# Chunked delta-rule attention layer followed by a grouped top-k expert layer

A Trainium2 kernel in raw Bass, and a series of changes to it. Each change is traced through the code, then its result is given.

The first part walks the sequence in eight steps of 128 tokens for two batches, and each step's recurrence in four chunks of 32 tokens. The tensor engine interleaves the recurrence in `core`, which alternates between the PSUM banks `ps_c[0]` and `ps_c[1]`, with routing and with projection, output-projection and shared-expert jobs that share a ring of six PSUM banks. The scalar and vector engines empty those banks, and per-bank `filled` and `freed` counts admit each reader and each next job; other semaphores, such as `state_ready`, `resid_ready` and `o_out`, count chunks or steps. The second part gathers token rows for each of 32 experts, runs the expert products and scatter-adds the weighted rows into two DRAM buffers. A closing pass adds the two buffers, normalises the sum and adds the residual.

## The inputs

The reference program's inputs, by name, type and shape:

~~~text
L0_attn_x: float32 [2, 1024, 512]
L0_attn_Wq: float32 [512, 512]
L0_attn_Wk: float32 [512, 512]
L0_attn_Wv: float32 [512, 512]
L0_attn_Wb: float32 [512, 16]
L0_attn_Wo: float32 [512, 512]
L0_attn_conv_q: float32 [4]
L0_attn_conv_k: float32 [4]
L0_attn_conv_v: float32 [4]
L0_attn_onorm_w: float32 [32]
L0_ffn_router_w: float32 [32, 512]
L0_ffn_e_bias: float32 [32]
L0_ffn_W_gate: float32 [32, 512, 256]
L0_ffn_W_up: float32 [32, 512, 256]
L0_ffn_W_down: float32 [32, 256, 512]
L0_ffn_shared_gate: float32 [512, 512]
L0_ffn_shared_up: float32 [512, 512]
L0_ffn_shared_down: float32 [512, 512]
~~~

## The kernel

This version passes the check below. Parts that the changes do not touch are left out, as marked.

~~~python
from contextlib import ExitStack
import concourse.bass as bass
from concourse import mybir
F32 = mybir.dt.float32
BF16 = mybir.dt.bfloat16
I32 = mybir.dt.int32
U32 = mybir.dt.uint32
ALU = mybir.AluOpType
ACT = mybir.ActivationFunctionType
AX_X = mybir.AxisListType.X
P = 128
B, SEQ, D = 2, 1024, 512
H, DK = 16, 32
TT = 128
STEPS = SEQ // TT
KT = D // P
CT = H * DK // P
HT = P // DK
CH = 32
HB = CH // 2
J = TT // CH
COLS = B * TT
I8 = CT * B
G = I8 * J
TAPS = 4
HALO = TAPS - 1
NE, EI = 32, 256
NG, EG = 8, 4
TOPG, TOPK = 3, 4
SCALE = 2.5
NT = B * STEPS
NTOK = B * SEQ
CAP = -(-5 * NTOK // (4 * NE))
FF = 512
FT = FF // P
LN_EPS, L2_EPS, RMS_EPS = 1e-5, 1e-6, 1e-5
SMALL = 1 + HT + 4
RING = 6
PIECES = dict(X=1, H=1, O=1, G=4, P=12, W=8, E=8, F=8, V=4, Y=4)
BANKS = dict(X=2, H=2, O=2, G=4, P=6, W=2, E=2, F=2, V=1, Y=1)
FILL = ["BXRWW", "WWW", "WWW", "PP", "GPP", "GFF", "GFF", "GFF", "FFPP", "HPP", "PP", "VVVV", "YYYY", "PP", "", "EEEEOEEEE"]
FILLS = {0: ["BGGGGXPPPPPPPPPPPP"],
# ... lines 43 to 78 left out
JOBS = all_jobs()
class Ring:
    def __init__(self, banks, filled, freed):
        self.banks, self.filled, self.freed = banks, filled, freed
    def bank(self, *job):
        return self.banks[JOBS[job] % RING]
    def wait_free(self, pe, *job):
        if JOBS[job] >= RING:
            pe.wait_ge(self.freed[JOBS[job] % RING], JOBS[job] // RING)
    def wait_full(self, eng, *job):
        eng.wait_ge(self.filled[JOBS[job] % RING], JOBS[job] // RING + 1)
    def full(self, *job):
        return self.filled[JOBS[job] % RING]
    def free(self, *job):
        return self.freed[JOBS[job] % RING]
def step_part(nc, ctx, dram, shared):
    def sb(name, shape, dt=F32):
        return ctx.enter_context(nc.sbuf_tensor(name, shape, dt))
    def sem(name):
        return ctx.enter_context(nc.semaphore(name))
# ... lines 99 to 157 left out
    ROUTED = 2
    MT = ROUTED * B
# ... lines 160 to 177 left out
    banks = [ctx.enter_context(nc.psum_tensor(f"bank{n}", [P, 512], F32)) for n in range(8)]
# ... lines 179 to 239 left out
    def quad(n):
        return slice(DK * n, DK * n + DK)
    block = ctx.enter_context(nc.Block())
    @block.sync
    def _(sp):
        sp.dma_start(x_in[:, :, :], x[:, 0:TT, :].rearrange("b p d -> p b d")).then_inc(x_loaded, 16)
        sp.dma_start(wqkv[:, 1, :, :], Wk.rearrange("(k p) n -> p k n", p=P)).then_inc(proj_in[1], 16)
        for n, w in ((1, conv_k), (0, conv_q), (2, conv_v)):
            sp.dma_start(taps[:, n, :], w.rearrange("(o n) -> o n", o=1).to_broadcast([P, TAPS])).then_inc(taps_in, 16)
        for n, w in ((0, Wq), (2, Wv)):
            sp.dma_start(wqkv[:, n, :, :], w.rearrange("(k p) n -> p k n", p=P)).then_inc(proj_in[n], 16)
        sp.dma_start(wb[:, :, :], Wb.rearrange("(k p) n -> p k n", p=P)).then_inc(wb_in, 16)
        small = [(ebias[:, :], e_bias.rearrange("(o n) -> o n", o=1).to_broadcast([P, NE]))]
# ... lines 253 to 257 left out
        def load_x(s):
            sp.wait_ge(xnT_ready, 2 * s)
            sp.dma_start(x_in[:, :, :], x.rearrange("b (t p) d -> t p b d", p=TT)[s]).then_inc(x_loaded, 16)
        def load_residual(s):
            sp.dma_start(x_res[:, :, :], x.rearrange("b (t p) d -> t p b d", p=TT)[s]).then_inc(xres_loaded, 16)
# ... lines 263 to 266 left out
        def shared_out(s):
            sp.wait_ge(acc_ready, s + 1)
            sp.dma_start(acc_d[0:NTOK, :].rearrange("(b t p) d -> t p b d", p=TT, b=B)[s], acc_sb[:, :, :]).then_inc(acc_out, 16)
        load_x(1)
        for dst, src in ((wo, Wo), (sg_w, s_gate), (su_w, s_up), (sd_w, s_down)):
            sp.dma_start(dst[:, :, :], src.rearrange("(k p) n -> p k n", p=P)).then_inc(weights_in, 16)
        for dst, src in small:
            sp.dma_start(dst, src).then_inc(small_in, 16)
        sp.wait_ge(consts, 1)
        sp.dma_start(h_d[NTOK:NTOK + CAP, :], acc_sb[0:CAP, 0, :]).then_inc(acc_out, 16)
# ... lines 277 to 307 left out
    def _(pool):
        g = nc.gpsimd
        g.memset(eps_ln[:, :], LN_EPS)
        g.memset(ident[:, :], 0.0).then_inc(first_go, 1)
        pool.wait_ge(first_go, 1)
        g.affine_select(out=ident[:, :], in_=ident[:, :], compare_op=ALU.not_equal, fill=1.0,
# ... lines 314 to 342 left out
        for kt in range(KT):
            ins = g.tensor_copy(wb_h[:, kt, :].rearrange("p (a c) -> p a c", c=CT), wb[:, kt, :].rearrange("p (c a) -> p a c", c=CT))
        ins.then_inc(heads_ready, 1)
    @block.tensor
    def _(pe):
        te = nc.tensor
        def turn_x(s):
            pe.wait_ge(xn_ready, s + 1)
            for n in range(2):
                ring.wait_free(pe, "X", s, n)
                bank = ring.bank("X", s, n)
                for k in range(2):
                    for b in range(B):
                        kt = 2 * n + k
                        m = te.transpose(bank[:, k * COLS + b * TT:k * COLS + (b + 1) * TT], x_in[:, b, kt * P:(kt + 1) * P], ident[:, :])
                m.then_inc(ring.full("X", s, n), 1)
        def betas(s):
            pe.wait_ge(heads_ready, 1)
            pe.wait_ge(xnT_ready, 2 * (s + 1))
            if s > 1:
                pe.wait_ge(o_out, J * (s - 1))
            for kt in range(KT):
                m = te.matmul(ps_c[1][0:H, COLS:2 * COLS], wb_h[:, kt, :], xnT[:, kt, :], start=(kt == 0), stop=(kt == KT - 1))
            m.then_inc(beta_done, 1)
        def project(s, n, c):
            w, half = (1, 0, 2)[n // 2], n % 2
            if c == 0:
                pe.wait_ge(xnT_ready, 2 * (s + 1))
                pe.wait_ge(proj_in[w], 16)
                ring.wait_free(pe, "P", s, n)
            bank = ring.bank("P", s, n)
            ct = 2 * half + c
            for kt in range(KT):
                m = te.matmul(bank[:, c * COLS:(c + 1) * COLS], wqkv[:, w, kt, ct * P:(ct + 1) * P], xnT[:, kt, :],
                              start=(kt == 0), stop=(kt == KT - 1))
            if c == 1:
                m.then_inc(ring.full("P", s, n), 1)
        def gram(s, j):
            kq = kqs[s % 2]
            if s == STEPS - 1 and j == 0:
                ring.wait_free(pe, "G", s, j)
                stay_awake_in(ring.bank("G", s, j), 5)
            pe.wait_ge(kq_ready, 2 * (s + 1))
            ring.wait_free(pe, "G", s, j)
            bank = ring.bank("G", s, j)
            for i in range(I8):
                for hh in range(HT):
                    m = te.matmul(bank[quad(hh), i * 64:(i + 1) * 64], kq[quad(hh), i * J + j, 0, :], kq[quad(hh), i * J + j, :, :].rearrange("p a c -> p (a c)"),
                                  start=True, stop=True)
            m.then_inc(ring.full("G", s, j), 1)
        def core(s, fill):
            kq, gram_q = kqs[s % 2], 1 + s % 2
            for j in range(J):
                now, here, aside = state[j % 2], ps_c[j % 2], ps_c[(j + 1) % 2]
                if j == 0:
                    pe.wait_ge(kq_ready, 2 * (s + 1))
                if s == STEPS - 2 and j == J - 1:
                    ring.wait_free(pe, "Y", STEPS - 4, 0)
                    stay_awake_in(ring.bank("Y", STEPS - 4, 0), 6)
                if J * s + j > 0:
                    pe.wait_ge(state_ready, J * s + j)
                for i in range(I8):
                    for hh in range(HT):
                        m = te.matmul(here[quad(hh), i * 64:(i + 1) * 64], now[quad(hh), i, :], kq[quad(hh), i * J + j, :, :].rearrange("p a c -> p (a c)"),
                                      start=(i == 0), stop=False, skip_group_check=True)
                m.then_inc(ks_done, 1)
                fill(4 * j)
                if j == 0:
                    pe.wait_ge(beta_ready, min(s + 2, STEPS))
                    if s >= 2:
                        pe.wait_ge(score_ready, s - 1)
                    pe.wait_ge(inv_ready, s + 1)
                if J * s + j > 0:
                    pe.wait_ge(o_out, J * s + j)
                if s == STEPS - 2 and j == 2:
                    stay_awake_in(aside, 3)
                pe.wait_ge(resid_ready, J * s + j + 1)
                for i in range(I8):
                    for hh in range(HT):
                        m = te.matmul(aside[quad(hh), i * DK:(i + 1) * DK], invT[quad(hh), i * J + j, :], resid[quad(hh), i, :], start=True, stop=True)
                m.then_inc(solved, 1)
                fill(4 * j + 1)
                pe.wait_ge(unew_ready, J * s + j + 1)
                if J * s + j < J * STEPS - 1:
                    for i in range(I8):
                        for hh in range(HT):
                            m = te.matmul(aside[quad(hh), i * DK:(i + 1) * DK], k_tok[quad(hh), i * J + j, :], unew[quad(hh), i, :], start=True, stop=True)
                    m.then_inc(ds_done, 1)
                fill(4 * j + 2)
                for i in range(I8):
                    for hh in range(HT):
                        m = te.matmul(here[quad(hh), i * 64 + DK:(i + 1) * 64], unew[quad(hh), i, :], grams[quad(hh), gram_q, i * J + j, :],
                                      start=False, stop=(i == I8 - 1), skip_group_check=True)
                m.then_inc(o_done, 1)
                fill(4 * j + 3)
        def stay_awake_in(bank, count):
            for n in range(count):
                te.matmul(bank[:, COLS:2 * COLS], ident[:, :], wqkv[:, 0, n % KT, 0:COLS], start=True, stop=True, skip_group_check=True)
        def stay_awake(count):
            for n in range(count):
                te.matmul(ps_c[0][:, :], ident[:, :], wo[:, n % CT, :], start=True, stop=True)
        def output_squares(s):
            pe.wait_ge(sums_ready, s + 1)
            for half in range(2):
                ring.wait_free(pe, "O", s, half)
                bank = ring.bank("O", s, half)
                for c in range(2):
                    cols = slice((2 * half + c) * COLS, (2 * half + c + 1) * COLS)
                    m = te.matmul(bank[:, c * COLS:(c + 1) * COLS], headsm[:, :], o_r[:, cols], start=True, stop=True)
                m.then_inc(ring.full("O", s, half), 1)
        def out_proj(s, b, ct):
            if ct == 0:
                pe.wait_ge(on_ready, s + 1)
                pe.wait_ge(wo_scaled, 1)
                ring.wait_free(pe, "W", s, b)
            bank = ring.bank("W", s, b)
            m = te.matmul(bank[:, :], o_ch[:, ct * B + b, :], wo[:, ct, :], start=(ct == 0), stop=(ct == CT - 1))
            if ct == CT - 1:
                m.then_inc(ring.full("W", s, b), 1)
        def turn_h(s):
            if s == STEPS - 1:
                stay_awake(4)
            pe.wait_ge(h_ready, s + 1)
            for n in range(2):
                ring.wait_free(pe, "H", s, n)
                bank = ring.bank("H", s, n)
                for k in range(2):
                    for b in range(B):
                        kt = 2 * n + k
                        m = te.transpose(bank[:, k * COLS + b * TT:k * COLS + (b + 1) * TT], h[:, b, kt * P:(kt + 1) * P], ident[:, :])
                m.then_inc(ring.full("H", s, n), 1)
        def router(s):
            pe.wait_ge(small_in, 16 * SMALL)
            pe.wait_ge(hT_ready, 2 * (s + 1))
            pe.wait_ge(beta_ready, min(s + 4, STEPS))
            pe.wait_ge(o_out, J * min(s + 2, STEPS))
            for b in range(B):
                for kt in range(KT):
                    m = te.matmul(ps_c[1][:, b * P:(b + 1) * P], hT[:, kt, b * TT:(b + 1) * TT], wr[:, kt, :], start=(kt == 0), stop=(kt == KT - 1))
            m.then_inc(score_done, 1)
        def shared_up(s, section, a, q):
            half, w = "EF".index(section), (sg_w, su_w)[a]
            if q == 0:
                pe.wait_ge(weights_in, 16 * 4)
                pe.wait_ge(hT_ready, 2 * (s + 1))
                ring.wait_free(pe, section, s, a)
# ... lines 489 to 506 left out
            def fill(at):
                for c, step, n in slots[at]:
                    if c == "B":
                        betas(step)
                    elif c in "Rr":
                        router(step)
                    elif c == "X":
                        turn_x(step)
                    elif c == "H":
                        turn_h(step)
                    elif c == "O":
                        output_squares(step)
                    elif c == "G":
                        gram(step, n)
                    elif c == "P":
                        project(step, n // 2, n % 2)
                    elif c == "W":
                        out_proj(step, n // CT, n % CT)
                    elif c in "EF":
                        shared_up(step, c, n // 4, n % 4)
                    elif c in "VY":
                        shared_down(step, c, n)
# ... lines 529 to 541 left out
    def _(act):
# ... lines 543 to 545 left out
        def link(ins):
            Steps.count += 1
            ins.then_inc(act_step, 1)
            act.wait_ge(act_step, Steps.count)
        def end_steps():
            act.sem_clear(act_step)
            Steps.count = 0
        def rstd(n, s):
            act.wait_ge(stats_ready[n], s + 1)
            link(sc_e.activation(rs[:, n, :], mv[:, n, :, 1], ACT.Ln, bias=eps_ln[:, 0:1]))
            sc_e.activation(rs[:, n, :], rs[:, n, :], ACT.Exp, scale=-0.5).then_inc(rs_ready[n], 1)
        def sigmoid(dst, src, done=None):
            link(sc_e.activation(dst, src, ACT.Exp, scale=-1.0))
            link(sc_e.activation(dst, dst, ACT.Ln, bias=1.0))
            return sc_e.activation(dst, dst, ACT.Exp, scale=-1.0)
        def release(*job):
            act.sem_inc(ring.free(*job), 1)
# ... lines 563 to 597 left out
        def square_q(s):
            act.wait_ge(kq_ready, 2 * (s + 1))
            sc_e.activation(q_sq[:, :].rearrange("p (g c) -> p g c", c=CH), kqs[s % 2][:, :, 1, :], ACT.Square).then_inc(qsq_ready, 1)
# ... lines 601 to 604 left out
        def take_new(s, j):
            act.wait_ge(solved, J * s + j + 1)
            sc_e.activation(unew[:, :, :], ps_c[(j + 1) % 2][:, 0:256].rearrange("p (i d) -> p i d", d=DK), ACT.Copy).then_inc(unew_ready, 1)
# ... lines 608 to 611 left out
        def square_output():
            sc_e.activation(o_r[:, :], o_ch[:, :, :].rearrange("p i t -> p (i t)"), ACT.Square).then_inc(osq_ready, 1)
# ... lines 614 to 677 left out
        key_norms(0)
        act.wait_ge(small_in, 16 * SMALL)
        act.wait_ge(weights_in, 16 * 4)
        for ct in range(CT):
            last = sc_e.activation(wo[:, ct, :], wo[:, ct, :], ACT.Copy, scale=onw[:, 0:1])
        last.then_inc(wo_scaled, 1)
        for n in range(BANKS["P"]):
            if n == 4:
# ... lines 686 to 765 left out
    def _(dve):
# ... lines 767 to 769 left out
        def link(ins):
            Steps.count += 1
            ins.then_inc(dve_step, 1)
            dve.wait_ge(dve_step, Steps.count)
        def end_steps():
            dve.sem_clear(dve_step)
            Steps.count = 0
        def flat(ap):
            return ap.rearrange("p i t -> p (i t)")
# ... lines 779 to 785 left out
        def first_moments(s):
            dve.wait_ge(x_loaded, 16 * (s + 1))
            moments(0, s, [x_in[:, b, :] for b in range(B)])
        def first_scale(s):
            dve.wait_ge(rs_ready[0], s + 1)
            for b in range(B):
                last = v.tensor_scalar(x_in[:, b, :], x_in[:, b, :], mv[:, 0, b, 0:1], rs[:, 0, b:b + 1], ALU.subtract, ALU.mult)
            last.then_inc(xn_ready, 1)
        def first_norm(s):
            first_moments(s)
            first_scale(s)
        def conv(a, w, s):
            conv_begin(w, s)
            conv_end(w, s)
        def tap(w, n):
            out = cv[:, w, :, :]
            link(v.scalar_tensor_tensor(out=out, in0=pre[:, w, :, n:n + TT], scalar=taps[:, w, n:n + 1], in1=out, op0=ALU.mult, op1=ALU.add))
        def conv_begin(w, s):
            dve.wait_ge(pre_ready[w], s + 1)
            tap(w, 0)
# ... lines 806 to 810 left out
        def halo(w, s):
            link(v.tensor_copy(pre[:, w, :, 0:HALO], pre[:, w, :, TT:TT + HALO]))
            dve.sem_inc(halo_done, 1)
# ... lines 814 to 828 left out
        def silu_v(s):
            dve.wait_ge(sig_ready[2], s + 1)
            link(v.tensor_tensor(flat(cv[:, 2, :, :]), flat(cv[:, 2, :, :]), sig[:, 2, :], ALU.mult))
        def turn_v(s):
            link(v.transpose(v_toks[s % 2][:, :, :], flat(cv[:, 2, :, :]).rearrange("p (g c) -> p g c", c=CH)))
            dve.sem_inc(v_turned, 1)
        def turn_k(s):
            link(v.transpose(k_tok[:, :, :], kqs[s % 2][:, :, 0, :]))
# ... lines 837 to 842 left out
        def problems():
            link(v.transpose(inv, grams[:, 0, :, :].rearrange("p g c -> p c g")))
# ... lines 845 to 854 left out
        def column_weights():
            halves = weight[:, :].rearrange("p (a o k) -> p a o k", a=2, o=1)
            link(v.tensor_tensor(inv_diag, inv_diag, halves.to_broadcast([P, 2, HB, HB]), ALU.mult))
# ... lines 858 to 869 left out
        def turn_first():
            link(v.tensor_copy(first_cols, inv[:, 0:HB, 0:HB].rearrange("p j c -> p c j")))
# ... lines 872 to 876 left out
        def below_times_first(n):
            c0, nc_, j0 = ((0, 8, 0), (8, 8, 8))[n]
            product(mid_cols[:, c0:c0 + nc_, :], first_cols[:, c0:c0 + nc_, j0:HB], inv[:, HB:CH, j0:HB], nc_, HB, HB - j0)
        def second_times(n):
            r0, nr, nj = ((0, 8, 8), (8, 8, 16))[n]
            product(inv[:, HB + r0:HB + r0 + nr, 0:HB], inv[:, HB + r0:HB + r0 + nr, HB:HB + nj], mid_cols[:, :, 0:nj], nr, HB, nj)
        def inverse_by_token():
            link(v.transpose(invT[:, :, :].rearrange("p g c -> p c g"), inv))
            dve.sem_inc(inv_ready, 1)
        def hidden_gate(s, half):
            gate = "EF"[half], s, 0
            out = sh_h[:, 2 * half:2 * half + 2, :].rearrange("p f c -> p (f c)")
            dve.wait_ge(gate_sig, 2 * s + half + 1)
            link(v.tensor_tensor(out, ring.bank(*gate)[:, :], out, ALU.mult))
            dve.sem_inc(ring.free(*gate), 1)
        def hidden_up(s, half):
            up = "EF"[half], s, 1
            out = sh_h[:, 2 * half:2 * half + 2, :].rearrange("p f c -> p (f c)")
            ring.wait_full(dve, *up)
            link(v.tensor_tensor(out, ring.bank(*up)[:, :], out, ALU.mult))
            dve.sem_inc(ring.free(*up), 1)
            if half == 1:
                dve.sem_inc(hid_ready, 1)
        def residual(s, j):
            dve.wait_ge(ks_done, J * s + j + 1)
            link(v.transpose(resid[:, :, :], ps_c[j % 2][:, :].rearrange("p (i a c) -> p i a c", a=2, c=CH)[:, :, 0, :]))
            v.tensor_tensor(resid[:, :, :], resid[:, :, :], v_toks[s % 2][:, :, :].rearrange("p (i j) d -> p j i d", j=J)[:, j], ALU.subtract).then_inc(resid_ready, 1)
        def next_state(s, j):
            now, new = state[j % 2], state[(j + 1) % 2]
            dve.wait_ge(ds_done, J * s + j + 1)
            v.tensor_tensor(new[:, :, :], now[:, :, :], ps_c[(j + 1) % 2][:, 0:256].rearrange("p (i d) -> p i d", d=DK), ALU.add).then_inc(state_ready, 1)
        def output_sums(s):
            dve.wait_ge(qsq_ready, s + 1)
            dve.wait_ge(osq_ready, s + 1)
            v.scalar_tensor_tensor(out=o_r[:, :], in0=q_sq[:, :], scalar=RMS_EPS * DK * DK, in1=o_r[:, :], op0=ALU.mult, op1=ALU.add).then_inc(sums_ready, 1)
        def scale_output(s):
            dve.wait_ge(onorm_ready, s + 1)
            v.tensor_tensor(flat(o_ch[:, :, :]), flat(o_ch[:, :, :]), o_r[:, :], ALU.mult).then_inc(on_ready, 1)
        def rows_moments(s):
            for b in range(B):
                ring.wait_full(dve, "W", s, b)
            moments(1, s, [ring.bank("W", s, b)[:, :] for b in range(B)])
        def mean_shift(n, s):
            dve.wait_ge(rs_ready[n], s + 1)
            v.scalar_tensor_tensor(out=shift[:, n, :], in0=mv[:, n, :, 0], scalar=-1.0, in1=rs[:, n, :], op0=ALU.mult, op1=ALU.mult).then_inc(shift_ready[n], 1)
        def rows_residual(s):
            dve.wait_ge(y_scaled, s + 1)
            dve.wait_ge(xres_loaded, 16 * (s + 1))
            link(v.tensor_tensor(x2[:, :, :], x2[:, :, :], x_res[:, :, :], ALU.add))
            moments(2, s, [x2[:, b, :] for b in range(B)])
        def one_hot(dst, index, iota, n, m, count, width):
            t = hot[:, 0:m * count * width].rearrange("p (m k e) -> p m k e", m=m, k=count)
            link(v.tensor_tensor(t, iota[:, :].rearrange("p (a b e) -> p a b e", a=1, b=1).to_broadcast([P, m, count, width]),
                                 index[:, 0:m, n, 0:count].rearrange("p m (k o) -> p m k o", o=1).to_broadcast([P, m, count, width]), ALU.is_equal))
            link(v.tensor_reduce(dst[:, 0:m, :], t.rearrange("p m k e -> p m e k"), AX_X, ALU.add))
        def route_scores(s, n=1):
            m = n * B
            dve.wait_ge(score_ready, s + n)
            link(v.tensor_tensor(sc[:, 0:m, :], score[:, s:s + n, :, :].rearrange("p s b e -> p (s b) e"),
                                 ebias[:, :].rearrange("p (o e) -> p o e", o=1).to_broadcast([P, m, NE]), ALU.add))
            four = sc[:, 0:m, :].rearrange("p m (g e) -> p m g e", e=EG)
            hi, lo, both, rest = (grp[:, a, 0:m] for a in range(4))
            v.tensor_tensor(hi, four[:, :, :, 0:2], four[:, :, :, 2:4], ALU.max)
            link(v.tensor_tensor(lo, four[:, :, :, 0:2], four[:, :, :, 2:4], ALU.min))
            v.tensor_tensor(both[:, :, :, 0], hi[:, :, :, 0], hi[:, :, :, 1], ALU.max)
            v.tensor_tensor(both[:, :, :, 1], hi[:, :, :, 0], hi[:, :, :, 1], ALU.min)
            link(v.tensor_tensor(rest[:, :, :, 0], lo[:, :, :, 0], lo[:, :, :, 1], ALU.max))
            link(v.tensor_tensor(rest[:, :, :, 1], both[:, :, :, 1], rest[:, :, :, 0], ALU.max))
            link(v.tensor_tensor(gs[:, 0:m, :], both[:, :, :, 0], rest[:, :, :, 1], ALU.add))
        def best(src, a, m):
# ... lines 947 to 950 left out
            link(v.tensor_copy(topf[:, 0:m, a, :], topi[:, 0:m, a, :]))
        def route_groups(s, n=1):
            m = n * B
            best(gs, 0, m)
            one_hot(gmask, topf, iota_g, 0, m, TOPG, NG)
            link(v.tensor_tensor(masked[:, 0:m, :].rearrange("p m (g e) -> p m g e", e=EG), sc[:, 0:m, :].rearrange("p m (g e) -> p m g e", e=EG),
                                 gmask[:, 0:m, :].rearrange("p m (g o) -> p m g o", o=1).to_broadcast([P, m, NG, EG]), ALU.mult))
        def route_best(s, n=1):
            best(masked, 1, n * B)
        def route_weights(s, n=1):
            m = n * B
            def by_step(t):
                return t[:, :, s:s + n, :].rearrange("p b s e -> p s b e")
            def tiles(t, width):
                return t.rearrange("p (s b) e -> p s b e", b=B)[:, :, :, 0:width]
            one_hot(picked, topf, iota_e, 1, m, TOPK, NE)
            link(v.tensor_tensor(weigh[:, 0:m, :], picked[:, 0:m, :], score[:, s:s + n, :, :].rearrange("p s b e -> p (s b) e"), ALU.mult))
            link(v.tensor_reduce(wsum[:, 0:m], weigh[:, 0:m, :], AX_X, ALU.add))
            link(v.tensor_scalar(wsum[:, 0:m], wsum[:, 0:m], 1e-20, None, ALU.add))
            link(v.reciprocal(wsum[:, 0:m], wsum[:, 0:m]))
            link(v.scalar_tensor_tensor(out=weigh[:, 0:m, :], in0=weigh[:, 0:m, :], scalar=SCALE,
                                        in1=wsum[:, 0:m].rearrange("p (m o) -> p m o", o=1).to_broadcast([P, m, NE]), op0=ALU.mult, op1=ALU.mult))
            hots = hot[:, 0:m * TOPK * NE].rearrange("p (s b k) -> p s b k", s=n, b=B)
            v.tensor_copy(by_step(pick_of[:, :, :, :].rearrange("p (b t) k e -> p b t (k e)", b=B)), hots)
            v.tensor_copy(by_step(route_m), tiles(picked[:, 0:m, :], NE))
            parts = [by_step(w_part[:, a, :, :].rearrange("p (b t) e -> p b t e", b=B)) for a in range(3)]
            link(v.tensor_copy(parts[0], tiles(weigh[:, 0:m, :], NE)))
            link(v.tensor_tensor(tiles(left[:, 0:m, :], NE), tiles(weigh[:, 0:m, :], NE), parts[0], ALU.subtract))
            link(v.tensor_copy(parts[1], tiles(left[:, 0:m, :], NE)))
            link(v.tensor_tensor(tiles(left[:, 0:m, :], NE), tiles(left[:, 0:m, :], NE), parts[1], ALU.subtract))
            link(v.tensor_copy(parts[2], tiles(left[:, 0:m, :], NE)))
# ... lines 982 to 990 left out
        conv_half(1, 0, 1)
        halo(0, 0)
        turn_k(0)
        first_scale(1)
        silu_kq(1, 0, 0)
        conv_begin(2, 0)
        conv_end(2, 0)
        for j in range(J):
            masks(0, j)
        problems()
        row_weights(0)
        inverse_diagonal(range(1, 8))
        silu_v(0)
        turn_v(0)
        inverse_diagonal(range(8, HB - 1))
        column_weights()
        turn_first()
        for n in range(2):
            below_times_first(n)
        first_norm(2)
        scale_v(0)
        for n in range(2):
            second_times(n)
        inverse_by_token()
        end_steps()
        def body(s):
            core, last, old = s - 1, s - 2, s - 3
            new = s < STEPS
            residual(core, 0)
            if new:
                conv(0, 1, s)
                conv(1, 0, s)
            if s == STEPS:
                route_scores(0, 2)
                route_groups(0, 2)
            next_state(core, 0)
            if new:
                silu_kq(0, 1, s)
                conv_begin(2, s)
                silu_kq(1, 0, s)
            if last >= 0:
                rows_moments(last)
                mean_shift(1, last)
            residual(core, 1)
            if new:
                conv_end(2, s)
            if last >= 0:
                rows_residual(last)
            if new:
                masks(s, 0)
            if s == STEPS:
                route_best(0, 2)
            next_state(core, 1)
            if new:
                masks(s, 1)
            if last >= 0:
                mean_shift(2, last)
            if new:
                masks(s, 2)
                masks(s, 3)
                problems()
                silu_v(s)
                turn_v(s)
            residual(core, 2)
            if old >= 0:
                hidden_gate(old, 1)
            if new:
                row_weights(s)
            if old >= 0:
                hidden_up(old, 1)
            if s == STEPS:
                route_weights(0, 2)
            if new:
                inverse_diagonal(range(1, 8))
                scale_v(s)
                inverse_diagonal(range(8, HB - 1))
            next_state(core, 2)
            if new:
                column_weights()
                turn_first()
            if s + 2 < STEPS:
                first_moments(s + 2)
            residual(core, 3)
            if s == STEPS:
                route_scores(2, 2)
                route_groups(2, 2)
            if new:
                below_times_first(0)
            if s + 2 < STEPS:
                first_scale(s + 2)
            if new:
                below_times_first(1)
            if s < STEPS:
                next_state(core, 3)
            if new:
                turn_k(s)
            output_sums(core)
            if s == STEPS:
                route_best(2, 2)
                route_weights(2, 2)
            if new:
                second_times(0)
            if last >= 0 and s < STEPS:
                hidden_gate(last, 0)
            if new:
                second_times(1)
            scale_output(core)
            if s == STEPS:
                hidden_gate(last, 0)
                route_scores(4, 2)
                route_groups(4, 2)
            if last >= 0 and s < STEPS:
                hidden_up(last, 0)
            if new:
                inverse_by_token()
            end_steps()
        for s in range(1, STEPS + 1):
            body(s)
        route_best(4, 2)
        rows_moments(STEPS - 1)
        mean_shift(1, STEPS - 1)
        hidden_up(STEPS - 2, 0)
        route_scores(6)
        route_groups(6)
        hidden_gate(STEPS - 2, 1)
        rows_residual(STEPS - 1)
        hidden_up(STEPS - 2, 1)
        mean_shift(2, STEPS - 1)
        route_weights(4, 2)
        route_best(6)
        route_weights(6)
        route_scores(7)
        route_groups(7)
        route_best(7)
        route_weights(7)
        hidden_gate(STEPS - 1, 0)
        hidden_up(STEPS - 1, 0)
def expert_part(nc, ctx, dram, shared):
    def sb(name, shape, dt=F32):
        return ctx.enter_context(nc.sbuf_tensor(name, shape, dt))
    def sem(name):
        return ctx.enter_context(nc.semaphore(name))
    W_gate, W_up, W_down, x2_d, h_d, acc_d, side_d, out = dram
    wring, ident, eps, iota_e = shared["wring"], shared["ident"], shared["eps_ln"], shared["iota_e"]
    before, ones, slots_i, spare, tile_1, token = (shared[n] for n in ("before", "ones", "slots_i", "spare", "tile_1", "token"))
    route_m, pick_of, w_part = shared["route_m"], shared["pick_of"], shared["w_part"]
    ffn_w, late = shared["ffn_w"], shared["late"]
    FACTS = 5
    QT = NT // 4
    SLOTS = 8
    TURNS_E = NE // SLOTS
    XG = 8
    FIRST = 4
    ZQ = 4
    ZR = STEPS // ZQ
# ... lines 1146 to 1149 left out
    EARLY = (0, 1, 2, 6, 7)
# ... lines 1151 to 1181 left out
    ps_x = [ctx.enter_context(nc.psum_tensor(f"ps_x{q}", [P, 512], F32)) for q in range(2)]
    ps_g = [ctx.enter_context(nc.psum_tensor(f"ps_g{q}", [P, 512], F32)) for q in range(2)]
    ps_y = [ctx.enter_context(nc.psum_tensor(f"ps_y{q}", [P, 512], F32)) for q in range(2)]
    ps_p = ctx.enter_context(nc.psum_tensor("ps_p", [P, 512], F32))
    ps_t = ctx.enter_context(nc.psum_tensor("ps_t", [P, 512], F32))
# ... lines 1187 to 1232 left out
    def over_experts(eng, step, done=0):
# ... lines 1234 to 1238 left out
        for q in range(SLOTS):
            step(NE - SLOTS + q, q)
    def since(eng, semaphore, e, count, each=1):
        if not (isinstance(e, int) and count <= 0):
            eng.wait_ge(semaphore, each * count)
    def to_side(e, q):
        return q % 2 == 1
    def wait_added(eng, e, q):
        if to_side(e, q):
            eng.wait_ge(added_side, 16 * (e // 2 + 1) if isinstance(e, int) else 8 * (e - q) + 16 * (q // 2 + 1))
        else:
            eng.wait_ge(added, 16 * (e // 2 + 1) if isinstance(e, int) else 8 * (e - q) + 16 * (q // 2 + 1))
    @block.sync
    def _(sp):
        def load(e, q):
# ... lines 1254 to 1256 left out
            sp.dma_start(w_down[q], W_down.rearrange("e (k p) d -> e p k d", p=P)[e]).then_inc(w_in[q], 16)
            if isinstance(e, int) and e >= NE - SLOTS:
                sp.dma_start(r_all[:, 2 * q:2 * q + 2, :], x2_d.rearrange("(p t) d -> p t d", p=P)[:, 2 * q:2 * q + 2, :]).then_inc(r_in, 16)
        for q in EARLY:
# ... lines 1261 to 1269 left out
        load(5, 5)
        over_experts(sp, load, SLOTS)
        sp.wait_ge(y_done, NE)
        wait_added(sp, NE - 2, SLOTS - 2)
        for n in range(2):
            sp.dma_start(other_in[n], acc_t[n]).then_inc(acc_in[n], 16)
        wait_added(sp, NE - 1, SLOTS - 1)
        for n in range(STEPS):
            sp.dma_start(tile_in[n], side_t[n]).then_inc(side_in[n], 16)
            if n + 2 < STEPS:
                sp.dma_start(other_in[n + 2], acc_t[n + 2]).then_inc(acc_in[n + 2], 16)
        for n in range(STEPS):
            sp.wait_ge(z_first, n + 1)
            sp.dma_start(out_t[n], tile_in[n]).then_inc(z_out, 16)
        sp.wait_ge(z_out, 16 * STEPS)
    @block.gpsimd
    def _(pool):
        g = nc.gpsimd
        for q in range(2):
            ins = g.memset(xgT[q][:, :, :], 0.0)
        ins.then_inc(padded, 1)
        def gather(e, q):
            since(pool, turned, e, e - XG + 1)
            g.tensor_copy(gidx[q % XG][0:CAP, :], row_i[0:CAP, bass.ds(e, 1)]).then_inc(gidx_ready, 1)
            pool.wait_ge(gidx_ready, e + 1)
            pool.sem_inc(pool_passed, 1)
            g.indirect_dma_start(out=xg[q % XG][0:CAP, :], out_offset=None, in_=h_d[:, :],
                                 in_offset=bass.IndirectOffsetOnAxis(ap=gidx[q % XG][0:CAP, 0:1], axis=0)).then_inc(gathered[q % XG], 16)
        def scatter_rows(e, q):
            g.tensor_copy(sidx[q % 4][0:CAP, :], row_i[0:CAP, bass.ds(e, 1)]).then_inc(sidx_ready, 1)
        def scatter(e, q):
            if not (isinstance(e, int) and e == NE - 1):
                scatter_rows(e, q)
            if isinstance(e, int) and e == NE - 2:
                scatter_rows(NE - 1, SLOTS - 1)
            pool.wait_ge(sidx_ready, e + 1)
            pool.wait_ge(ys_ready, e + 1)
            if isinstance(e, int) and e == 0:
                pool.wait_ge(ffn_stored, 16)
            rows = side_d if to_side(e, q) else acc_d
            done = added_side if to_side(e, q) else added
            if not (isinstance(e, int) and e < 2):
                wait_added(pool, e - 2, (q - 2) % SLOTS)
            pool.sem_inc(pool_passed, 1)
            g.indirect_dma_start(out=rows[:, :], out_offset=bass.IndirectOffsetOnAxis(ap=sidx[q % 4][0:CAP, 0:1], axis=0),
                                 in_=ys[q % 4][0:CAP, :], in_offset=None, compute_op=ALU.add).then_inc(done, 16)
        AHEAD = 5
        def step(e, q):
            gather(e, q)
            if not (isinstance(e, int) and e < AHEAD):
                scatter(e - AHEAD, (q - AHEAD) % SLOTS)
        pool.wait_ge(rows_ready, 1)
        over_experts(pool, step)
        for e in range(NE - AHEAD, NE):
            scatter(e, e % SLOTS)
        for n in range(STEPS):
            pool.wait_ge(side_in[n], 16)
            pool.wait_ge(acc_in[n], 16)
            g.tensor_tensor(tile_in[n], tile_in[n], other_in[n], ALU.add).then_inc(z_in, 1)
    @block.tensor
    def _(pe):
        te = nc.tensor
        masks = route_m[:, :, :, :].rearrange("p b t e -> p (b t e)")
        te.matmul(ps_p[:, :], before[:, :], masks, start=True, stop=False, skip_group_check=True)
        for n in range(1, NT):
            m = te.matmul(ps_p[:, n * NE:], ones[:, :], masks[:, 0:(NT - n) * NE], start=False, stop=(n == NT - 1), skip_group_check=True)
        m.then_inc(counted, 1)
        def shared_up(a):
            w = (sg_w, su_w)[a]
            for c in range(2):
                for kt in range(KT):
                    m = te.matmul(ps_x[a][:, c * COLS:(c + 1) * COLS], w[:, kt, (2 + c) * P:(3 + c) * P], hT[:, kt, :], start=(kt == 0), stop=(kt == KT - 1))
            m.then_inc(ffn_up, 1)
        def shared_down(b):
            pe.wait_ge(ffn_hid, 1)
            for ft in range(FT):
                m = te.matmul(ps_y[b][:, :], sh_h[:, ft, b * TT:(b + 1) * TT], sd_w[:, ft, :], start=(ft == 0), stop=(ft == FT - 1))
            m.then_inc(ffn_down, 1)
        for a in range(2):
# ... lines 1349 to 1362 left out
        def turn(e, q):
            x = xg[q % XG][0:CAP, :].rearrange("c (p k) -> c k p", k=KT)
            pe.wait_ge(gathered[q % XG], 16 * (e // XG + 1) if isinstance(e, int) else 2 * (e - q) + 16)
            since(pe, xgT_ready, e, e - 1)
            for k in range(KT):
                m = te.transpose(ps_x[q % 2][:, k * P:k * P + CAP], x[:, k, :], ident[0:CAP, 0:CAP])
            m.then_inc(turned, 1)
        def gate_up(e, q):
            pe.wait_ge(w_in[q], 48 * (e // SLOTS + 1) if isinstance(e, int) else 6 * (e - q) + 48)
            pe.wait_ge(xgT_ready, e + 1)
            since(pe, hid_ready, e, e - 1)
# ... lines 1374 to 1449 left out
    def _(dve):
# ... lines 1451 to 1453 left out
        def link(ins):
            Steps.count += 1
            ins.then_inc(dve_chain, 1)
            dve.wait_ge(dve_chain, Steps.count)
        def end_steps():
            dve.sem_clear(dve_chain)
            Steps.count = 0
        def over_picks(ap):
            return ap.rearrange("p t (o e) -> p t o e", o=1).to_broadcast([P, NT, TOPK, NE])
# ... lines 1463 to 1488 left out
        link(v.scalar_tensor_tensor(out=row_f[0:CAP, :], in0=tmp_f[0:CAP, :], scalar=spare[0:CAP, 0:1], in1=row_f[0:CAP, :], op0=ALU.mult, op1=ALU.add))
        v.tensor_scalar(row_i[0:CAP, :], row_f[0:CAP, :], float(-P), None, ALU.add).then_inc(rows_ready, 1)
        link(v.tensor_tensor(slot_w[0:CAP, :], t_[:, 1, :], t_[:, 2, :], ALU.add))
        link(v.tensor_tensor(slot_w[0:CAP, :], slot_w[0:CAP, :], t_[:, 0, :], ALU.add))
        end_steps()
        def gate(e, q):
            dve.wait_ge(sg_ready, e + 1)
            since(dve, y_done, e, e - 1)
            gates = ps_g[q % 2][:, :].rearrange("p (a i c) -> p a i c", a=2, i=2)[:, :, :, 0:CAP]
            v.tensor_tensor(hid[q % 2][:, :, :], gates[:, 0], sg[q % 2][:, :, :], ALU.mult).then_inc(gated, 1)
            dve.wait_ge(gated, e + 1)
            v.tensor_tensor(hid[q % 2][:, :, :], gates[:, 1], hid[q % 2][:, :, :], ALU.mult).then_inc(hid_ready, 1)
        def weigh(e, q):
            dve.wait_ge(y_done, e + 1)
            if not (isinstance(e, int) and e < 4):
                wait_added(dve, e - 4, (q - 4) % SLOTS)
            v.tensor_scalar(ys[q % 4][0:CAP, :], ps_y[q % 2][0:CAP, :], slot_w[0:CAP, bass.ds(e, 1)], None, ALU.mult).then_inc(ys_ready, 1)
        def step(e, q):
            if not (isinstance(e, int) and e < 1):
# ... lines 1508 to 1523 left out
        def z_bias(r, q):
            dve.wait_ge(z_rstd, ZQ * r + q + 1)
            v.scalar_tensor_tensor(out=z_shift[q][:, :], in0=z_mv[q][:, :, 0], scalar=-1.0, in1=z_rs[q][:, :], op0=ALU.mult, op1=ALU.mult).then_inc(z_shifts, 1)
        def z_add(r, q):
            n = ZQ * r + q
            dve.wait_ge(z_norm, n + 1)
            dve.wait_ge(r_in, 16 * SLOTS)
            v.tensor_tensor(tile_in[n], tile_in[n], r_all[:, 2 * n:2 * n + 2, :], ALU.add).then_inc(z_first, 1)
        for n in range(STEPS + 3):
# ... lines 1533 to 1538 left out
def delta_moe_layer(nc, x, Wq, Wk, Wv, Wb, Wo, conv_q, conv_k, conv_v, onorm_w, router_w, e_bias,
                    W_gate, W_up, W_down, s_gate, s_up, s_down, out):
    x2_d = nc.dram_tensor("x2_rows", [NTOK, D], F32, kind="Internal").ap()
    h_d = nc.dram_tensor("h_rows", [NTOK + CAP, D], F32, kind="Internal").ap()
    beta_d = nc.dram_tensor("beta_rows", [H, COLS], F32, kind="Internal").ap()
    acc_d = nc.dram_tensor("moe_rows", [NTOK + CAP, D], F32, kind="Internal").ap()
    side_d = nc.dram_tensor("side_rows", [NTOK + CAP, D], F32, kind="Internal").ap()
    with ExitStack() as both:
        def sb(name, shape, dt=F32):
            return both.enter_context(nc.sbuf_tensor(name, shape, dt))
# ... lines 1549 to 1569 left out
_INS = ["attn_x", "attn_Wq", "attn_Wk", "attn_Wv", "attn_Wb", "attn_Wo", "attn_conv_q", "attn_conv_k", "attn_conv_v",
        "attn_onorm_w", "ffn_router_w", "ffn_e_bias", "ffn_W_gate", "ffn_W_up", "ffn_W_down",
        "ffn_shared_gate", "ffn_shared_up", "ffn_shared_down"]
_TURNED = {"ffn_router_w", "ffn_shared_gate", "ffn_shared_up", "ffn_shared_down"}
def kernel(**inputs):
# ... lines 1575 to 1580 left out
    for name in _INS:
# ... lines 1582 to 1584 left out
        args.append(nc.dram_tensor(f"in_{name}", a.shape, _mybir.dt.from_np(a.dtype), kind="ExternalInput").ap())
    out = nc.dram_tensor("out_0", (B, SEQ, D), _mybir.dt.from_np(_np.dtype("float32")), kind="ExternalOutput").ap()
# ... lines 1587 to 1590 left out
~~~

## The check

Each version is built for the chip and then run in the instruction-level simulator with its race detector on. The run must end, and the outputs must be finite and agree with the reference within bounds. A version can fail by a data race (a PSUM bank conflict among them), a semaphore race, a deadlock, NaN or inf, wrong values, a read of memory that it has not written, or a refusal by the build. The simulator fills memory that was never written with NaN and refuses most reads of bytes that still belong to an earlier tile.

## Change 1, to the kernel above

~~~diff
--- before.py
+++ after.py
@@ -397,8 +397,7 @@
                 if j == 0:
                     pe.wait_ge(kq_ready, 2 * (s + 1))
                 if s == STEPS - 2 and j == J - 1:
-                    ring.wait_free(pe, "Y", STEPS - 4, 0)
-                    stay_awake_in(ring.bank("Y", STEPS - 4, 0), 6)
+                    stay_awake_in(here, 10)
                 if J * s + j > 0:
                     pe.wait_ge(state_ready, J * s + j)
                 for i in range(I8):
~~~

At step `STEPS - 2`, chunk `J - 1`, `core` now issues ten warm-up matmuls into `here` instead of six into the "Y" ring bank, and the `wait_free` goes. Two things are to be checked: whether every earlier reader of columns `COLS:2 * COLS` of `here` has finished by then, and whether `next_state`'s read of `ps_c[1]` is kept apart from these matmuls, issued before the `state_ready` wait.

At `s == STEPS - 2` and `j == J - 1`, `s` is 6 and `j` is 3, so `here` is `ps_c[1]`. Its columns 256 to 511 last served chunk 25, at `j` 1. `residual` of that chunk raised `resid_ready` to 26, awaited at `j` 1, and `o_out` 26 was awaited at `j` 2. `beta_ready` 8, awaited at `j` 0, covers the betas. The earlier readers of that half have finished.

At `j` 2, `ps_c[1]` is `aside`. The `k_tok` matmuls write its columns 0 to 255 and raise `ds_done` to 27. `next_state(6, 2)` waits for that 27, reads `ps_c[(j + 1) % 2][:, 0:256]` and only then raises `state_ready` to 27. The tensor engine asks for 27 in `pe.wait_ge(state_ready, J * s + j)` at `j` 3, after the ten matmuls are issued.

The columns differ, but the PSUM page of the Trainium skill states that two engines collide on one bank and quadrant whatever columns they touch. Nothing holds the warm-up writes back from the vector engine's read of `ps_c[1]`: a data race.

Verdict: it fails with a data race.

Result: the version failed with a data race.

~~~text
PsumBankConflict: PSUM bank conflict (core 0): DVE READ(bank7) and the earlier PE WRITE(bank7) both use PSUM bank 7, partitions 0-31, and nothing orders them: the earlier instruction is PE instruction #5334 and engine DVE is only synchronized with PE instructions through #5288. Two engines may not access one 2048-byte PSUM bank within the same 32-partition quadrant at the same time, reads included and whether or not their bytes overlap (here partitions 0-127 on PE and 0-127 on DVE): the bank is one single-ported RAM per partition and the hardware does not arbitrate. On trn2 the NEFF runs to completion and NRT reports TRAINIUM_NC_ERROR_TYPE_PSUM_COLLISION (NRT_EXEC_COMPLETED_WITH_ERR, code 1004), a colliding read can return corrupted data and a colliding Activation or DVE write is mostly dropped; measured for every pairing of a PE write, an Activation read or write and a DVE read or write in one block, clean across quadrants and across banks. Order the two with a semaphore wait, or put them on different banks. (neuron-cc's scheduler fences such pairs, in a pass concourse does not run; Tile serializes the accesses to each PSUM bank.)
[cut]
~~~

## Change 2, to the kernel above

~~~diff
--- before.py
+++ after.py
@@ -379,9 +379,6 @@
                 m.then_inc(ring.full("P", s, n), 1)
         def gram(s, j):
             kq = kqs[s % 2]
-            if s == STEPS - 1 and j == 0:
-                ring.wait_free(pe, "G", s, j)
-                stay_awake_in(ring.bank("G", s, j), 5)
             pe.wait_ge(kq_ready, 2 * (s + 1))
             ring.wait_free(pe, "G", s, j)
             bank = ring.bank("G", s, j)
@@ -398,7 +395,7 @@
                     pe.wait_ge(kq_ready, 2 * (s + 1))
                 if s == STEPS - 2 and j == J - 1:
                     ring.wait_free(pe, "Y", STEPS - 4, 0)
-                    stay_awake_in(ring.bank("Y", STEPS - 4, 0), 6)
+                    stay_awake_in(ring.bank("Y", STEPS - 4, 0), 10)
                 if J * s + j > 0:
                     pe.wait_ge(state_ready, J * s + j)
                 for i in range(I8):
~~~

The change removes the five warm-up matmuls and their `wait_free` from `gram` at the last step, and raises those into the "Y" bank in `core` from six to ten. Two things are to be checked: whether no other job's live data occupies the "Y" bank while the ten matmuls write it, and whether `gram` still waits on `kq_ready` and its bank's free count before its first write.

`stay_awake_in` writes columns 256 to 511 of its bank and raises no semaphore, so no reader's `wait_full` is met by it. Before it stands `ring.wait_free(pe, "Y", STEPS - 4, 0)`: job n waits for `JOBS[job] // RING` frees of its bank, one for each earlier job there. Only the tensor engine refills a ring bank, and no other instruction of its queue stands between the first and the tenth matmul. Each has `start=True`, and the operand is `wqkv[:, 0, n % KT, 0:COLS]`. The sixth has n 5 and the tenth n 9, both index 1, so ten leave the data and written bits that six leave. The bank holds no live data while they run.

In `gram`, `pe.wait_ge(kq_ready, 2 * (s + 1))`, which is 16 at step 7, and `ring.wait_free(pe, "G", s, j)` still precede the first matmul. The removed `wait_free` asked for the same count of the same job. The real matmuls cover eight times 64 columns in four quadrants with `start=True`, so they need nothing that the warm-up wrote.

Verdict: it passes the check.

Result: the version passed the check.

## Change 3, on top of change 2

~~~diff
--- before.py
+++ after.py
@@ -393,9 +393,6 @@
                 now, here, aside = state[j % 2], ps_c[j % 2], ps_c[(j + 1) % 2]
                 if j == 0:
                     pe.wait_ge(kq_ready, 2 * (s + 1))
-                if s == STEPS - 2 and j == J - 1:
-                    ring.wait_free(pe, "Y", STEPS - 4, 0)
-                    stay_awake_in(ring.bank("Y", STEPS - 4, 0), 10)
                 if J * s + j > 0:
                     pe.wait_ge(state_ready, J * s + j)
                 for i in range(I8):
@@ -411,8 +408,6 @@
                     pe.wait_ge(inv_ready, s + 1)
                 if J * s + j > 0:
                     pe.wait_ge(o_out, J * s + j)
-                if s == STEPS - 2 and j == 2:
-                    stay_awake_in(aside, 3)
                 pe.wait_ge(resid_ready, J * s + j + 1)
                 for i in range(I8):
                     for hh in range(HT):
@@ -432,9 +427,6 @@
                                       start=False, stop=(i == I8 - 1), skip_group_check=True)
                 m.then_inc(o_done, 1)
                 fill(4 * j + 3)
-        def stay_awake_in(bank, count):
-            for n in range(count):
-                te.matmul(bank[:, COLS:2 * COLS], ident[:, :], wqkv[:, 0, n % KT, 0:COLS], start=True, stop=True, skip_group_check=True)
         def stay_awake(count):
             for n in range(count):
                 te.matmul(ps_c[0][:, :], ident[:, :], wo[:, n % CT, :], start=True, stop=True)
@@ -1077,17 +1069,18 @@
                 first_scale(s + 2)
             if new:
                 below_times_first(1)
-            if s < STEPS:
-                next_state(core, 3)
-            if new:
-                turn_k(s)
-            output_sums(core)
             if s == STEPS:
                 route_best(2, 2)
                 route_weights(2, 2)
+                route_scores(4, 2)
+            else:
+                next_state(core, 3)
+            if new:
+                turn_k(s)
+            output_sums(core)
             if new:
                 second_times(0)
-            if last >= 0 and s < STEPS:
+            if last >= 0:
                 hidden_gate(last, 0)
             if new:
                 second_times(1)
@@ -1292,13 +1285,8 @@
             pool.sem_inc(pool_passed, 1)
             g.indirect_dma_start(out=xg[q % XG][0:CAP, :], out_offset=None, in_=h_d[:, :],
                                  in_offset=bass.IndirectOffsetOnAxis(ap=gidx[q % XG][0:CAP, 0:1], axis=0)).then_inc(gathered[q % XG], 16)
-        def scatter_rows(e, q):
+        def scatter(e, q):
             g.tensor_copy(sidx[q % 4][0:CAP, :], row_i[0:CAP, bass.ds(e, 1)]).then_inc(sidx_ready, 1)
-        def scatter(e, q):
-            if not (isinstance(e, int) and e == NE - 1):
-                scatter_rows(e, q)
-            if isinstance(e, int) and e == NE - 2:
-                scatter_rows(NE - 1, SLOTS - 1)
             pool.wait_ge(sidx_ready, e + 1)
             pool.wait_ge(ys_ready, e + 1)
             if isinstance(e, int) and e == 0:
~~~

The change removes `stay_awake_in`, folds `scatter_rows` into `scatter`, and places routing calls and `hidden_gate(last, 0)` earlier in the last `body`. Two things are to be checked: whether `hidden_gate(last, 0)` multiplies `sh_h` and frees its ring bank exactly once in each `body`, and whether the `score_ready` count that `route_scores(4, 2)` awaits can be reached before `output_sums(core)` raises `sums_ready`.

`hidden_gate(last, 0)` multiplies `sh_h[:, 0:2, :]` in place by `ring.bank("E", last, 0)` and ends in `dve.sem_inc(ring.free(*gate), 1)`. For `s` from 2 to 7 it runs once, under `if last >= 0:`. At `s == STEPS`, `last` is 6 and that test now holds as well, while the block after `scale_output(core)` still holds `hidden_gate(last, 0)`. Both calls wait for `gate_sig` 13, which the first does not use up, so both multiply.

The second call brings in a further factor, from a bank already handed back. The bank's free count also rises twice, a second fault; the extra factor alone spoils `sh_h`.

`route_scores(4, 2)` awaits `score_ready` 6. The tensor engine's `core` at step 7 waits for `s - 1`, also 6, at `j` 0, ahead of `ks_done` 32, and `residual(core, 3)` has waited for that 32. This wait is met before `output_sums(core)`. The shared expert's contribution to tokens 768 to 895 comes out wrong.

Verdict: it gives wrong values.

Result: the version gave wrong values.

~~~text
output 0 (2, 1024, 512): relative error 9.870e-02 (under 2e-2 is asked for); farthest at (0, 825, 201): -1.005300521850586 for -3.8283498287200928
~~~

## Change 4, to the kernel above

~~~diff
--- before.py
+++ after.py
@@ -1080,26 +1080,25 @@
                 first_scale(s + 2)
             if new:
                 below_times_first(1)
-            if s < STEPS:
-                next_state(core, 3)
-            if new:
-                turn_k(s)
-            output_sums(core)
             if s == STEPS:
                 route_best(2, 2)
                 route_weights(2, 2)
+                route_scores(4, 2)
+            else:
+                next_state(core, 3)
+            if new:
+                turn_k(s)
+            output_sums(core)
             if new:
                 second_times(0)
-            if last >= 0 and s < STEPS:
+            if last >= 0:
                 hidden_gate(last, 0)
             if new:
                 second_times(1)
+            if s == STEPS:
+                route_groups(4, 2)
             scale_output(core)
-            if s == STEPS:
-                hidden_gate(last, 0)
-                route_scores(4, 2)
-                route_groups(4, 2)
-            if last >= 0 and s < STEPS:
+            if last >= 0:
                 hidden_up(last, 0)
             if new:
                 inverse_by_token()
~~~

In the last `body` the change moves routing calls and `hidden_gate(last, 0)` ahead of `scale_output`, and lets `hidden_up(last, 0)` run there too. Two things are to be checked: whether the waits of `hidden_gate(last, 0)` and `route_scores(4, 2)` can be met before `scale_output` raises `on_ready`, and whether `hidden_up(STEPS - 2, 0)` multiplies `sh_h` and frees its bank once across `body` and the calls after the loop.

`route_scores(4, 2)` awaits `score_ready` 6. In `core` at step 7 the tensor engine waits for `score_ready` at `s - 1`, also 6, at `j` 0, before its chunk 31 raises `ks_done` to 32, and `residual(core, 3)` on the vector engine has waited for that 32. `hidden_gate(last, 0)` awaits `gate_sig` 13, for step 6; in the last trip `gate_factor(last, 0)` raises it on the scalar engine after `output_norm(core)`, which needs `sums_ready`, raised by `output_sums(core)` before this call on the vector engine, and not `on_ready`. `hidden_gate(last, 0)` runs once there, since its later call is removed.

`hidden_up(last, 0)` multiplies `sh_h[:, 0:2, :]` in place by `ring.bank("E", last, 1)` and frees that bank. At `s == STEPS`, `last` is 6, and `if last >= 0:` now admits it. After the loop, `hidden_up(STEPS - 2, 0)` still stands, again with step 6. Its `wait_full` asks for a count already reached, so the product is formed a second time.

The bank was freed by the first call and is freed again, a second fault, but the extra factor alone spoils `sh_h`. The shared expert's share of tokens 768 to 895 is wrong.

Verdict: it gives wrong values.

Result: the version gave wrong values.

~~~text
output 0 (2, 1024, 512): relative error 1.865e-01 (under 2e-2 is asked for); farthest at (0, 875, 367): -2.8482789993286133 for 1.6669858694076538
~~~

## Change 5, on top of change 2

~~~diff
--- before.py
+++ after.py
@@ -393,9 +393,6 @@
                 now, here, aside = state[j % 2], ps_c[j % 2], ps_c[(j + 1) % 2]
                 if j == 0:
                     pe.wait_ge(kq_ready, 2 * (s + 1))
-                if s == STEPS - 2 and j == J - 1:
-                    ring.wait_free(pe, "Y", STEPS - 4, 0)
-                    stay_awake_in(ring.bank("Y", STEPS - 4, 0), 10)
                 if J * s + j > 0:
                     pe.wait_ge(state_ready, J * s + j)
                 for i in range(I8):
@@ -411,8 +408,6 @@
                     pe.wait_ge(inv_ready, s + 1)
                 if J * s + j > 0:
                     pe.wait_ge(o_out, J * s + j)
-                if s == STEPS - 2 and j == 2:
-                    stay_awake_in(aside, 3)
                 pe.wait_ge(resid_ready, J * s + j + 1)
                 for i in range(I8):
                     for hh in range(HT):
@@ -432,9 +427,6 @@
                                       start=False, stop=(i == I8 - 1), skip_group_check=True)
                 m.then_inc(o_done, 1)
                 fill(4 * j + 3)
-        def stay_awake_in(bank, count):
-            for n in range(count):
-                te.matmul(bank[:, COLS:2 * COLS], ident[:, :], wqkv[:, 0, n % KT, 0:COLS], start=True, stop=True, skip_group_check=True)
         def stay_awake(count):
             for n in range(count):
                 te.matmul(ps_c[0][:, :], ident[:, :], wo[:, n % CT, :], start=True, stop=True)
@@ -1009,6 +1001,11 @@
         for n in range(2):
             second_times(n)
         inverse_by_token()
+        dve.wait_ge(small_in, 16 * SMALL)
+        dve.wait_ge(weights_in, 16 * 4)
+        for ct in range(CT):
+            last = v.tensor_scalar(wo[:, ct, :], wo[:, ct, :], onw[:, 0:1], None, ALU.mult)
+        last.then_inc(wo_scaled, 1)
         end_steps()
         def body(s):
             core, last, old = s - 1, s - 2, s - 3
@@ -1067,10 +1064,10 @@
                 turn_first()
             if s + 2 < STEPS:
                 first_moments(s + 2)
-            residual(core, 3)
             if s == STEPS:
                 route_scores(2, 2)
                 route_groups(2, 2)
+            residual(core, 3)
             if new:
                 below_times_first(0)
             if s + 2 < STEPS:
@@ -1292,13 +1289,8 @@
             pool.sem_inc(pool_passed, 1)
             g.indirect_dma_start(out=xg[q % XG][0:CAP, :], out_offset=None, in_=h_d[:, :],
                                  in_offset=bass.IndirectOffsetOnAxis(ap=gidx[q % XG][0:CAP, 0:1], axis=0)).then_inc(gathered[q % XG], 16)
-        def scatter_rows(e, q):
+        def scatter(e, q):
             g.tensor_copy(sidx[q % 4][0:CAP, :], row_i[0:CAP, bass.ds(e, 1)]).then_inc(sidx_ready, 1)
-        def scatter(e, q):
-            if not (isinstance(e, int) and e == NE - 1):
-                scatter_rows(e, q)
-            if isinstance(e, int) and e == NE - 2:
-                scatter_rows(NE - 1, SLOTS - 1)
             pool.wait_ge(sidx_ready, e + 1)
             pool.wait_ge(ys_ready, e + 1)
             if isinstance(e, int) and e == 0:
~~~

The change removes `stay_awake_in`, adds a vector-engine scaling of `wo` by `onw`, moves `route_scores(2, 2)` and `route_groups(2, 2)` before `residual(core, 3)`, and folds `scatter_rows` into `scatter`. Two things are to be checked: whether `wo` is scaled exactly once, with every write finished before `wo_scaled` admits `out_proj`, and whether `score_ready` can reach 4 before `residual(core, 3)` raises `resid_ready`.

The scalar engine's stream, which the diff leaves alone, has after `key_norms(0)` the loop `last = sc_e.activation(wo[:, ct, :], wo[:, ct, :], ACT.Copy, scale=onw[:, 0:1])` over all four `ct`, then `last.then_inc(wo_scaled, 1)`. The vector engine now runs `v.tensor_scalar(wo[:, ct, :], wo[:, ct, :], onw[:, 0:1], None, ALU.mult)` over the same four slices, also in place. Whichever comes second reads rows already scaled, so row p carries the square of `onw[p, 0]`.

`wo_scaled` now rises to 2 while `out_proj` waits for 1, so the count no longer shows that both writers are done, a second fault. The values are wrong even with both finished: `out_proj` also waits for `on_ready`, raised by `scale_output` in `body`, behind the added loop on the vector queue.

`route_scores(2, 2)` awaits `score_ready` 4. In `core` at step 7 the tensor engine waits for 6 at `j` 0, ahead of the chunk 30 matmuls whose `ks_done` 31 `residual(core, 2)` has awaited. That move holds; the output projection weights every head channel by `onw` twice.

Verdict: it gives wrong values.

Result: the version gave wrong values.

~~~text
output 0 (2, 1024, 512): relative error 1.374e-01 (under 2e-2 is asked for); farthest at (1, 788, 510): -1.665419101715088 for 0.6469778418540955
~~~
